# A change to a kernel

A Trainium2 kernel in raw Bass. Each change is traced through the code before it is run; then its result is given, and at the end why.

## The inputs

From the reference program:

~~~python
kernel_name = 'mk_adj_preln_d1_adj_r2_b7f4cd'
_drawn_inputs = setup_inputs
def setup_inputs(seed: int=0):
    np.random.seed(seed)
    _w = jnp.asarray
    def _rec_inputs():
        import jax
        import jax.numpy as jnp
        _gk = jax.random.key(seed)
        x = -0.0005207 + 1.001 * jax.random.normal(jax.random.fold_in(_gk, 1), (4096, 128), jnp.float32)
        _a = jax.random.bernoulli(jax.random.fold_in(_gk, 2), 0.00195312, (4096, 4096))
        _a = jnp.logical_or(_a, jnp.swapaxes(_a, -1, -2))
        _a = jnp.logical_or(_a, jnp.eye(4096, dtype=bool))
        _af = _a.astype(jnp.float32)
        adj = _af
        return (x, adj)
    x, adj = _rec_inputs()
    def _L0_gnn_setup():
        import jax, jax.numpy as jnp
        import numpy as np
        N = 4096
        EMB = 128
        EDGE_P = 0.004
        LN_EPS = 1e-05
        def _layernorm(h, g, b):
            mu = jnp.mean(h, axis=-1, keepdims=True)
            var = jnp.mean(jnp.square(h - mu), axis=-1, keepdims=True)
            return (h - mu) * jax.lax.rsqrt(var + LN_EPS) * g + b
        key = jax.random.key(seed)
        ks = jax.random.split(key, 10)
        x = jax.random.normal(ks[0], (N, EMB), dtype=jnp.float32)
        adj = (jax.random.uniform(ks[1], (N, N)) < EDGE_P).astype(jnp.float32)
        adj = jnp.fill_diagonal(adj, 1.0, inplace=False)
        s = 1.0 / np.sqrt(EMB)
        W1 = jax.random.normal(ks[2], (EMB, EMB), dtype=jnp.float32) * s
        b1 = jax.random.normal(ks[3], (EMB,), dtype=jnp.float32) * s
        W2 = jax.random.normal(ks[4], (EMB, EMB), dtype=jnp.float32) * s
        b2 = jax.random.normal(ks[5], (EMB,), dtype=jnp.float32) * s
        W3 = jax.random.normal(ks[6], (EMB, EMB), dtype=jnp.float32) * s
        b3 = jax.random.normal(ks[7], (EMB,), dtype=jnp.float32) * s
        ones = jnp.ones((EMB,), jnp.float32)
        zeros = jnp.zeros((EMB,), jnp.float32)
        return {'x': x, 'adj': adj, 'W1': W1, 'b1': b1, 'W2': W2, 'b2': b2, 'W3': W3, 'b3': b3, 'g1': ones, 'be1': zeros, 'g2': ones, 'be2': zeros, 'g3': ones, 'be3': zeros}
    _L0_gnn_all = _L0_gnn_setup()
    _L0_gnn_in = {k: v for k, v in _L0_gnn_all.items() if k in ('W1', 'b1', 'W2', 'b2', 'W3', 'b3', 'g1', 'be1', 'g2', 'be2', 'g3', 'be3')}
    del _L0_gnn_all
    return {'x': x, 'adj': adj, 'L0_gnn_W1': _L0_gnn_in['W1'], 'L0_gnn_b1': _L0_gnn_in['b1'], 'L0_gnn_W2': _L0_gnn_in['W2'], 'L0_gnn_b2': _L0_gnn_in['b2'], 'L0_gnn_W3': _L0_gnn_in['W3'], 'L0_gnn_b3': _L0_gnn_in['b3'], 'L0_gnn_g1': _L0_gnn_in['g1'], 'L0_gnn_be1': _L0_gnn_in['be1'], 'L0_gnn_g2': _L0_gnn_in['g2'], 'L0_gnn_be2': _L0_gnn_in['be2'], 'L0_gnn_g3': _L0_gnn_in['g3'], 'L0_gnn_be3': _L0_gnn_in['be3']}
def setup_inputs(seed=0):
    import zlib
    import numpy as np
    out = dict(_drawn_inputs(seed))
    spreads = {'L0_gnn_g1': (1.0, 0.2),
     'L0_gnn_be1': (0.0, 0.1),
     'L0_gnn_g2': (1.0, 0.2),
     'L0_gnn_be2': (0.0, 0.1),
     'L0_gnn_g3': (1.0, 0.2),
     'L0_gnn_be3': (0.0, 0.1)}
    factors = {}
    for name, (base, spread) in spreads.items():
        noise = np.random.default_rng([zlib.crc32(name.encode()), seed]).standard_normal(out[name].shape)
        drawn = base * np.exp(spread * noise) if base else spread * noise
        out[name] = jnp.asarray(drawn.astype(out[name].dtype))
    for name, factor in factors.items():
        out[name] = (out[name] * factor).astype(out[name].dtype)
    return out
~~~

## The kernel

This version passes the check below. Parts that the changes do not touch are left out, as marked.

~~~python
from contextlib import ExitStack
import concourse.bass as bass
from concourse import mybir
FP32 = mybir.dt.float32
FP16 = mybir.dt.float16
FP8 = mybir.dt.float8e4
I32 = mybir.dt.int32
ALU = mybir.AluOpType
ACT = mybir.ActivationFunctionType
AX = mybir.AxisListType
P = 128
N = 4096
E = 128
T = N // P
CW = 512
NC = N // CW
TC = CW // P
LAYERS = 3
EPS = 1e-5
HS_SCALE = 4096.0
ACT_SHARE = ("act", "dve", "act", "dve", "act")
UNIT = 2048
SLOTS = 4
UPPER = [(k, c, min(UNIT, N - c)) for k in range(T) for c in range(k * P, N, UNIT)]
UPPER_OF = [[u for u, (kk, _, _) in enumerate(UPPER) if kk == k] for k in range(T)]
LUNIT = 1024
LSLOTS = 2
LOWER = [(k, c, min(LUNIT, k * P - c)) for k in range(T) for c in range(0, k * P, LUNIT)]
PARTS = 16
NA = 6
XPARTS = 4
USES, USES_OF = [("xT", 0, 0, "act"), ("h1", 0, 0, "dve")], []
_mirrors = 0
for _k in range(T):
    _first = len(USES)
    for _j in range(0, _k, TC):
        USES.append(("mirror", _j, min(TC, _k - _j), ACT_SHARE[_mirrors % len(ACT_SHARE)]))
        _mirrors += 1
    if _k // TC + 1 < NC:
        if _k % TC == 1:
            USES.insert(_first, ("xT", _k // TC + 1, 0, "act"))
        if _k % TC == 2:
            USES.insert(_first, ("h1", _k // TC + 1, 0, "dve"))
    USES_OF.append(list(range(_first, len(USES))))
def reads(engine, use):
    return sum(u[3] == engine for u in USES[:use + 1])
ITEMS = [(l, c, c * TC, TC) for l in range(LAYERS) for c in range(NC)]
_l, _c, _t, _n = ITEMS.pop()
ITEMS += [(_l, _c, _t, _n // 2), (_l, _c - 2, _t + _n // 2, _n // 2)]
LAST = 2 * NC
PACE, N_LAG, H_LAG = 12, 29, 33
WIDE = 4
FIRST_AT = [0] * NA + [(q - NA + 1) * T for q in range(NA, NC)]
FIRST_AT += [(NC - NA + max(WIDE, q - NC + 1)) * T for q in range(NC, LAST)]
FIRST_AT += [FIRST_AT[-1] + max(2, q - LAST + 1) * T for q in range(LAST, len(ITEMS))]
BACK_AT = []
for _q, _f in enumerate(FIRST_AT):
    _at = max(_f + 3, BACK_AT[-1] + (PACE if _q < LAST else 4) if BACK_AT else 0)
    if 0 < _q < LAST and BACK_AT[-1] + N_LAG <= _at:
        _at = max(_at, BACK_AT[-1] + H_LAG + 1)
    BACK_AT.append(_at)
RUNS = [[0]]
for _q in range(1, LAST):
    if BACK_AT[_q] > BACK_AT[_q - 1] + H_LAG:
        RUNS.append([])
    RUNS[-1].append(_q)
EV_UPPER = 0
EV_LOWER = EV_UPPER + len(UPPER)
EV_DIAG = EV_LOWER + len(LOWER)
EV_LO = EV_DIAG + NC
EV_END = EV_LO + LAYERS * T
VERIFY_STEP, VERIFY_RUN, VERIFY_LAST = 1, [18, 4, 4, 2], 7
_NORM = ["y", "stats", "moments", "variance", "rstd", "centred"]
_NEXT = ["n_transposed", "nT_copied", "projected", "h", "h_kept", "h_scaled", "hs_stored"]
_LAYER = ["row_transposed", "rowT_copied", "summed", "dinv_fetched", "residual_fetched", "scaled"]
STEPS = ([["row_summed", "dinv_found", "dinv_kept"] + _NORM + ["n"] + _NEXT]
         + [_LAYER + _NORM + ["gained", "n"] + _NEXT] * (LAYERS - 1)
         + [_LAYER + _NORM + ["gained", "n", "result"]])
def tile_begins(stage, i):
    return i * len(STEPS[stage]) + (1 + T * sum(len(STEPS[s]) for s in range(stage)))
def after(stage, i, step):
    return tile_begins(stage, i) + (STEPS[stage].index(step) + 1)
def general_sync(nc, sp, m):
    for stage in range(LAYERS + 1):
        with sp.Fori(0, T) as i:
            sp.wait_ge(m.step, tile_begins(stage, i))
            sp.dma_start(m.row[:, :], m.adj[bass.ts(i, P), :]).then_inc(m.row_in, 16)
            if stage in (0, LAYERS):
                sp.dma_start(m.xt[:, :], m.x[bass.ts(i, P), :]).then_inc(m.x_in, 16)
            if stage == LAYERS:
                sp.wait_ge(m.step, after(stage, i, "result"))
                sp.dma_start(m.out[bass.ts(i, P), :], m.result[:, :]).then_inc(m.stored, 16)
    sp.wait_ge(m.stored, 16 * T)
def general_tensor(nc, pe, m):
    for stage in range(LAYERS + 1):
        with pe.Fori(0, T) as i:
            if stage:
                pe.wait_ge(m.row_in, (i + (stage * T + 1)) * 16)
                for k in range(T):
                    last = nc.tensor.transpose(m.bank[k // TC][:, (k % TC) * P:(k % TC + 1) * P],
                                               m.row[:, k * P:(k + 1) * P], m.ident[:, :])
                last.then_inc(m.step, 1)
                pe.wait_ge(m.step, after(stage, i, "rowT_copied"))
                for k in range(T):
                    last = nc.tensor.matmul(m.bank[0][:, 0:E], m.rowT[:, k, :], m.hs[(stage - 1) % 2][:, k, :],
                                            start=(k == 0), stop=(k == T - 1))
                last.then_inc(m.step, 1)
            if stage < LAYERS:
                pe.wait_ge(m.step, after(stage, i, "n"))
                nc.tensor.transpose(m.bank[1][:, 0:P], m.n[:, :], m.ident[:, :]).then_inc(m.step, 1)
                pe.wait_ge(m.step, after(stage, i, "nT_copied"))
                nc.tensor.matmul(m.bank[2][:, 0:E], m.nT[:, :], m.w[:, stage, :], start=True,
                                 stop=True).then_inc(m.step, 1)
def general_scalar(nc, act, m):
    for stage in range(LAYERS + 1):
        with act.Fori(0, T) as i:
            if stage:
                act.wait_ge(m.step, after(stage, i, "row_transposed"))
                for c in range(NC):
                    last = nc.scalar.activation(m.rowT[:, c * TC:(c + 1) * TC, :], m.tiles(m.bank[c][:, :]), ACT.Copy)
                last.then_inc(m.step, 1)
            if stage < LAYERS:
                act.wait_ge(m.step, after(stage, i, "n_transposed"))
                nc.scalar.activation(m.nT[:, :], m.bank[1][:, 0:P], ACT.Copy).then_inc(m.step, 1)
def general_pool(nc, pool, m):
    for stage in range(LAYERS + 1):
        with pool.Fori(0, T) as i:
            if stage == 0:
                pool.wait_ge(m.step, after(stage, i, "row_summed"))
                nc.gpsimd.tensor_tensor(m.dinv_i[:, :], m.rowsum_i[:, :], m.mhalf[:, 0:1], ALU.pow).then_inc(m.step, 1)
            pool.wait_ge(m.step, after(stage, i, "moments"))
            nc.gpsimd.tensor_tensor(m.var[:, :], m.mv[:, 1:2], m.eps[:, :], ALU.add).then_inc(m.step, 1)
            pool.wait_ge(m.step, after(stage, i, "variance"))
            nc.gpsimd.tensor_tensor(m.rstd[:, :], m.var[:, :], m.mhalf[:, 0:1], ALU.pow).then_inc(m.step, 1)
def general_vector(nc, dve, m):
    def carry():
        nc.vector.memset(m.carrier[:, :], 0.0)
    nc.vector.memset(m.eps[:, :], EPS).then_inc(m.step, 1)
    for stage in range(LAYERS + 1):
        with dve.Fori(0, T) as i:
            def then(ins, step):
                ins.then_inc(m.step, 1)
                dve.wait_ge(m.step, after(stage, i, step))
            if stage:
# ... lines 145 to 148 left out
                then(nc.vector.tensor_copy(m.res_i[:, :], m.res[:, bass.ds(i, 1), :]), "residual_fetched")
                then(nc.vector.tensor_scalar(m.y[:, :], m.bank[0][:, 0:E], m.dinv_i[:, :], 0.0, ALU.mult, ALU.max),
                     "scaled")
                then(nc.vector.tensor_tensor(m.y[:, :], m.y[:, :], m.res_i[:, :], ALU.add), "y")
            else:
                dve.wait_ge(m.x_in, (i + 1) * 16)
                dve.wait_ge(m.row_in, (i + 1) * 16)
# ... lines 156 to 184 left out
def build(nc, x, adj, w, b, g, be, out):
# ... lines 186 to 189 left out
    with ctx:
        def sb(name, shape, dt):
            return ctx.enter_context(nc.sbuf_tensor(name, shape, dt))
        def sem(name):
            return ctx.enter_context(nc.semaphore(name))
# ... lines 195 to 226 left out
        xT = adj8[:, T - 5:T - 4, :].rearrange("p a n -> p (a n)").bitcast(FP32).rearrange("p (s n) -> p s n", n=CW)
# ... lines 228 to 231 left out
        def tiles_of(t):
            return t[:, :].rearrange("p (t e) -> p t e", e=E)
        def slots(first, n, width):
            return room[:, first:first + n * width].rearrange("p (s n) -> p s n", n=width)
# ... lines 236 to 242 left out
        bank = [ctx.enter_context(nc.psum_tensor(f"bank{i}", [P, CW], FP32)) for i in range(NC)]
        def tiles(ap):
            return ap.rearrange("p (t e) -> p t e", e=E)
# ... lines 246 to 256 left out
        spare_filled = sem("spare_filled")
        read_by = {"act": sem("spare_read_act"), "dve": sem("spare_read_dve")}
        parts_zero = sem("parts_zero")
        diag_ps = sem("diag_ps")
# ... lines 261 to 298 left out
        def place(cols):
            first = taken[0]
            taken[0] += cols
            return adj8[:, :, :].rearrange("p t n -> p (t n)").bitcast(FP32)[:, first:taken[0]]
# ... lines 303 to 309 left out
        m.res, m.dinv, m.ident, m.mhalf = nres, dinv, ident, mhalf
        m.w, m.b, m.g, m.be, m.bank, m.tiles = w_sb, b_bc, g_bc, be_bc, bank, tiles
        m.step = sem("general_step")
        m.row_in = sem("general_row_in")
        m.x_in = sem("general_x_in")
        m.stored = sem("general_stored")
        def unless_clean(eng):
            eng.wait_ge(clean_ok, 1)
            verdict = eng.alloc_register()
            eng.reg_load(verdict, clean[0:1, 0:1])
            return eng.If_eq(verdict, 0)
        block = ctx.enter_context(nc.Block())
        @block.sync
        def _(sp):
            for u, (k, c0, width) in enumerate(UPPER):
                if u >= SLOTS:
                    sp.wait_ge(converted, u - SLOTS + 1)
                    sp.wait_ge(checked, u - SLOTS + 1)
                sp.dma_start(stage[:, u % SLOTS, 0:width],
                             adj_v[k, :, c0:c0 + width]).then_inc(slot_in[u % SLOTS], 16)
            for v, (k, c0, width) in enumerate(LOWER):
                if v == 0:
                    sp.wait_ge(converted, len(UPPER))
                    sp.wait_ge(checked, len(UPPER))
                if v >= LSLOTS:
                    sp.wait_ge(verified, v - LSLOTS + 1)
                sp.dma_start(lstage[:, v % LSLOTS, 0:width],
                             adj_v[k, :, c0:c0 + width]).then_inc(lslot_in[v % LSLOTS], 16)
            for q in range(LAST, len(ITEMS)):
                _, _, t0, nt = ITEMS[q]
                sp.wait_ge(n_ok, q + 1)
                sp.dma_start(out_v[:, t0:t0 + nt, :], nres[:, t0:t0 + nt, :]).then_inc(out_done, 16)
            sp.wait_ge(out_done, 16 * (len(ITEMS) - LAST))
            with unless_clean(sp):
                general_sync(nc, sp, m)
        @block.gpsimd
        def _(pool):
            steps = [0]
            def chain(ins):
                steps[0] += 1
                ins.then_inc(pool_step, 1)
                pool.wait_ge(pool_step, steps[0])
            nc.gpsimd.memset(ident[:, :], 0.0).then_inc(ident_0, 1)
            nc.gpsimd.memset(mhalf[:, :], -0.5)
            nc.gpsimd.memset(rs_part[:, :, :], 0.0).then_inc(parts_zero, 1)
            nc.gpsimd.memset(ones[:, :], 1.0)
            pool.wait_ge(ident_0, 1)
            nc.gpsimd.affine_select(out=ident[:, :], in_=ident[:, :], compare_op=ALU.not_equal, fill=1.0,
                                    base=0, pattern=[[-1, P]], channel_multiplier=1).then_inc(ident_ok, 1)
            pool.wait_ge(ident_ok, 1)
            def rstd_of_x(i):
                pool.wait_ge(mv0_ok, i + 1)
                chain(nc.gpsimd.tensor_scalar(var0[:, :], mv0[:, :, 1], EPS, None, ALU.add))
                nc.gpsimd.tensor_tensor(rstd0[:, i * TC:(i + 1) * TC], var0[:, :], mhalf[:, :],
                                        ALU.pow).then_inc(rstd0_ok, 1)
            rstd_of_x(0)
            for k in range(T):
                if k % TC == 0 and k // TC + 1 < NC:
                    rstd_of_x(k // TC + 1)
                pool.wait_ge(converted, UPPER_OF[k][-1] + 1)
                if k:
                    for engine in ("act", "dve"):
                        pool.wait_ge(read_by[engine], reads(engine, USES_OF[k][-1]))
                width = PARTS // 2
                while width > 1:
                    chain(nc.gpsimd.tensor_tensor(rs_part[:, k, 0:width], rs_part[:, k, 0:width],
                                                  rs_part[:, k, width:2 * width], ALU.add))
                    width //= 2
                chain(nc.gpsimd.tensor_tensor(rowsum[:, k:k + 1], rs_part[:, k, 0:1], rs_part[:, k, 1:2], ALU.add))
                chain(nc.gpsimd.tensor_tensor(dinv[:, k:k + 1], rowsum[:, k:k + 1], mhalf[:, 0:1], ALU.pow))
                nc.gpsimd.tensor_scalar(dinv_in[:, k:k + 1], dinv[:, k:k + 1], HS_SCALE, None,
                                        ALU.mult).then_inc(dinv_ok, 1)
            nc.gpsimd.tensor_scalar(dinv_out[:, :], dinv[:, :], 1.0 / HS_SCALE, None, ALU.mult).then_inc(dout_ok, 1)
            def shift(q):
                l, _, t0, nt = ITEMS[q]
                pool.wait_ge(zg_ok, q + 1)
                nc.gpsimd.tensor_tensor(nres[:, t0:t0 + nt, :], tiles(yb[:, q % 2, :])[:, 0:nt, :],
                                        be_bc[:, l:l + 1, :].to_broadcast([P, nt, E]), ALU.add).then_inc(n_ok, 1)
            for q in range(len(ITEMS)):
                l, _, _, nt = ITEMS[q]
                if q == LAST:
                    pool.wait_ge(acc_done, LAST)
                    pool.dma_start(xb, x_v).then_inc(x_again, 16)
                    pool.wait_ge(x_again, 16)
                    nc.gpsimd.tensor_tensor(xb, xb, be_bc[:, LAYERS - 1:LAYERS, :].to_broadcast([P, T, E]),
                                            ALU.add).then_inc(xb_ok, 1)
                pool.wait_ge(mv_ok, q + 1)
                if q >= 2:
                    pool.wait_ge(z_ok, q - 1)
                chain(nc.gpsimd.tensor_scalar(vare[:, q % 2, 0:nt], mv[:, q % 2, 0:nt, 1], EPS, None, ALU.add))
                last = nc.gpsimd.tensor_tensor(rstd[:, q % 2, 0:nt], vare[:, q % 2, 0:nt], mhalf[:, 0:nt], ALU.pow)
                if q < LAST:
                    chain(last)
                    pool.wait_ge(nmean_ok, q + 1)
                    last = nc.gpsimd.tensor_tensor(nmr[:, q % 2, :], nmean[:, q % 2, :], rstd[:, q % 2, :], ALU.mult)
                last.then_inc(rstd_ok, 1)
                if q < LAST:
                    shift(q)
            with unless_clean(pool):
                general_pool(nc, pool, m)
        @block.scalar
        def _(act):
            tx = T // XPARTS
            for i in range(XPARTS):
                act.dma_start(x_sb[:, i * tx:(i + 1) * tx, :], x_v[:, i * tx:(i + 1) * tx, :]).then_inc(x_in[i], 16)
                if i == 0:
                    for l in range(LAYERS):
                        act.dma_start(w_sb[:, l, :], w[l]).then_inc(params_in, 16)
                        act.dma_start(b_bc[:, l, :], b[l].partition_broadcast(P)).then_inc(params_in, 16)
                        act.dma_start(g_bc[:, l, :], g[l].partition_broadcast(P)).then_inc(params_in, 16)
                        act.dma_start(be_bc[:, l, :], be[l].partition_broadcast(P)).then_inc(params_in, 16)
            def convert(u):
                k, c0, width = UPPER[u]
                act.wait_ge(slot_in[u % SLOTS], 16 * (u // SLOTS + 1))
                nc.scalar.activation(adj8[:, k, c0:c0 + width], stage[:, u % SLOTS, 0:width], ACT.Copy,
                                     accum_out=rs_part[:, k, u - UPPER_OF[k][0]:u - UPPER_OF[k][0] + 1],
                                     saturate=False).then_inc(converted, 1)
            def read_spare(use, k):
                kind, i, n, engine = USES[use]
                if engine != "act":
                    return
                act.wait_ge(spare_filled, use + 1)
                src = bank[NA + use % 2]
                if kind == "xT":
                    if i >= 2:
                        act.wait_ge(h1_ok, i - 1)
                    nc.scalar.activation(xT[:, i % 2, :], src[:, :], ACT.Copy).then_inc(read_by["act"], 1)
                else:
                    nc.scalar.activation(adj8[:, k, i * P:(i + n) * P], src[:, 0:n * P], ACT.Copy,
                                         accum_out=rs_part[:, k, 2 + i // TC:3 + i // TC],
                                         saturate=False).then_inc(read_by["act"], 1)
            def high_1(k):
                act.wait_ge(dinv_ok, k + 1)
                act.wait_ge(h1_ok, k // TC + 1)
                nc.scalar.activation(hs_a[:, k, 0, :], nres[:, k, :], ACT.Copy,
                                     scale=dinv_in[:, k:k + 1]).then_inc(hi1_ok, 1)
            act.wait_ge(parts_zero, 1)
            read_spare(0, 0)
            for k in range(T):
                if k == T - 5:
                    act.wait_ge(h1_ok, NC)
                uses, units = USES_OF[k], UPPER_OF[k]
                half = (len(uses) + 1) // 2
                convert(units[0])
                for use in uses[:half]:
                    read_spare(use, k)
                if k:
                    high_1(k - 1)
                for u in units[1:]:
                    convert(u)
                for use in uses[half:]:
                    read_spare(use, k)
            high_1(T - 1)
            def relu_out(q):
                _, bk, _, nt = ITEMS[q]
                act.wait_ge(acc_done, q + 1)
                if q == 0:
                    act.wait_ge(checked, len(UPPER))
                if q >= 2:
                    act.wait_ge(back_ps, q - 1)
                nc.scalar.activation(reluT[:, q % 2, 0:nt * P], bank[bk][:, 0:nt * P], ACT.Relu).then_inc(relu_ok, 1)
            def standardise(q):
                act.wait_ge(rstd_ok, q + 1)
                y = tiles(yb[:, q % 2, :])
                for t in range(TC):
                    last = nc.scalar.activation(y[:, t, :], y[:, t, :], ACT.Identity, bias=nmr[:, q % 2, t:t + 1],
                                                scale=rstd[:, q % 2, t:t + 1])
                last.then_inc(z_ok, 1)
            def copy_nT(q):
                act.wait_ge(nT_ps, q + 1)
                if q:
                    act.wait_ge(h_ps, q)
                nc.scalar.activation(nT[:, 0, :], bank[ITEMS[q][1]][:, :], ACT.Copy).then_inc(nT_ok, 1)
            def high(q):
                l, _, t0, nt = ITEMS[q]
                act.wait_ge(h_ok, q + 1)
                for t in range(nt):
                    k = t0 + t
                    last = nc.scalar.activation(hs_of[l + 1][:, k, 0, :], tiles(hb[:, 0, :])[:, t, :], ACT.Copy,
                                                scale=dinv_in[:, k:k + 1])
                last.then_inc(hi_ok, 1)
            for run in RUNS:
                ahead = 2 if run[0] == 0 else 1
                for q in run[:ahead]:
                    relu_out(q)
                for q in range(run[0], run[-1] + 3):
                    early = q in run and q + ahead in run and FIRST_AT[q + ahead] <= BACK_AT[q]
                    if early:
                        relu_out(q + ahead)
                    if q - 2 in run:
                        high(q - 2)
                    if q in run:
                        standardise(q)
                    if q + ahead in run and not early:
                        relu_out(q + ahead)
                    if q - 1 in run:
                        copy_nT(q - 1)
            for q in range(LAST, len(ITEMS)):
                relu_out(q)
            with unless_clean(act):
                general_scalar(nc, act, m)
        @block.vector
        def _(dve):
            def check(u):
                _, _, width = UPPER[u]
                dve.wait_ge(slot_in[u % SLOTS], 16 * (u // SLOTS + 1))
                if u >= 2:
                    dve.wait_ge(checked, u - 1)
                src = stage[:, u % SLOTS, 0:width]
                nc.vector.scalar_tensor_tensor(out=junk[:, u % 2, 0:width], in0=src, scalar=1.0, in1=src,
                                               op0=ALU.is_equal, op1=ALU.not_equal,
                                               accum_out=evidence[:, EV_UPPER + u:EV_UPPER + u + 1],
                                               saturate=False).then_inc(checked, 1)
            verifies = [0]
            def verify(n):
                for v in range(verifies[0], min(verifies[0] + n, len(LOWER))):
                    k, c0, width = LOWER[v]
                    dve.wait_ge(lslot_in[v % LSLOTS], 16 * (v // LSLOTS + 1))
                    src = lstage[:, v % LSLOTS, 0:width]
                    nc.vector.scalar_tensor_tensor(out=src, in0=src, scalar=1.0, in1=adj8[:, k, c0:c0 + width],
                                                   op0=ALU.mult, op1=ALU.not_equal,
                                                   accum_out=evidence[:, EV_LOWER + v:EV_LOWER + v + 1]
                                                   ).then_inc(verified, 1)
                verifies[0] = min(verifies[0] + n, len(LOWER))
            def verify_diagonal(d):
                dve.wait_ge(diag_ps, d + 1)
                if d:
                    dve.wait_ge(diag_ok, d)
                first = d * TC * (T + 1)
                own = adj8[:, :, :].rearrange("p t (s n) -> p (t s) n", n=P)[:, first:first + (TC - 1) * (T + 1) + 1:T + 1, :]
                nc.vector.scalar_tensor_tensor(out=diag_out, in0=tiles(bank[NC - 2 + d % 2][:, :]), scalar=1.0, in1=own,
                                               op0=ALU.mult, op1=ALU.not_equal,
                                               accum_out=evidence[:, EV_DIAG + d:EV_DIAG + d + 1],
                                               saturate=False).then_inc(diag_ok, 1)
            def norm_x(i):
# ... lines 545 to 552 left out
                for t in range(TC):
                    last = nc.vector.bn_aggr(mv0[:, t, :], st0[:, t, :])
                last.then_inc(mv0_ok, 1)
                dve.wait_ge(mv0_ok, i + 1)
                for t in range(TC):
                    xt = x_sb[:, i * TC + t, :]
                    last = nc.vector.tensor_scalar(xt, xt, mv0[:, t, 0:1], 0.0, ALU.subtract, ALU.max)
                last.then_inc(relu0_ok, 1)
            def h_1(i, src):
                dve.wait_ge(rstd0_ok, i + 1)
                for t in range(TC):
                    k = i * TC + t
                    last = nc.vector.scalar_tensor_tensor(out=nres[:, k, :], in0=tiles(src)[:, t, :],
                                                          scalar=rstd0[:, k:k + 1], in1=b_bc[:, 0, :],
                                                          op0=ALU.mult, op1=ALU.add)
                last.then_inc(h1_ok, 1)
            def read_spare(use, k):
                kind, i, n, engine = USES[use]
                if engine != "dve":
                    return
                dve.wait_ge(spare_filled, use + 1)
                src = bank[NA + use % 2]
                if kind == "h1":
                    h_1(i, src[:, :])
                    dve.wait_ge(h1_ok, i + 1)
                    nc.vector.memset(tick[:, :], 0.0).then_inc(read_by["dve"], 1)
                else:
                    nc.vector.tensor_scalar(adj8[:, k, i * P:(i + n) * P], src[:, 0:n * P], 0.0, 0.0, ALU.add, ALU.add,
                                            accum_out=rs_part[:, k, 2 + i // TC:3 + i // TC],
                                            saturate=False).then_inc(read_by["dve"], 1)
            def low_1(k):
                dve.wait_ge(hi1_ok, k + 1)
                nc.vector.scalar_tensor_tensor(out=hs_a[:, k, 1, :], in0=nres[:, k, :], scalar=dinv_in[:, k:k + 1],
                                               in1=hs_a[:, k, 0, :], op0=ALU.mult, op1=ALU.subtract,
                                               accum_out=evidence[:, EV_LO + k:EV_LO + k + 1]).then_inc(lo1_ok, 1)
            dve.wait_ge(ident_ok, 1)
            nc.vector.tensor_copy(ident8[:, :], ident[:, :], saturate=False).then_inc(const_ok, 1)
            dve.wait_ge(parts_zero, 1)
            norm_x(0)
            dve.wait_ge(params_in, 16 * 4 * LAYERS)
            read_spare(1, 0)
            for k in range(T):
                if k == T - 5:
                    dve.wait_ge(read_by["act"], reads("act", USES_OF[k][0] - 1))
                uses, units = USES_OF[k], UPPER_OF[k]
                half = (len(uses) + 1) // 2
                check(units[0])
                for use in uses[:half]:
                    read_spare(use, k)
                if k:
                    low_1(k - 1)
                for u in units[1:]:
                    check(u)
                for use in uses[half:]:
                    read_spare(use, k)
                if k % TC == 0 and k // TC + 1 < NC:
                    norm_x(k // TC + 1)
            low_1(T - 1)
            dve.wait_ge(dout_ok, 1)
            def residual(q):
                l, bk, t0, nt = ITEMS[q]
                dve.wait_ge(back_ps, q + 1)
                if 2 <= q < LAST:
                    dve.wait_ge(n_ok, q - 1)
                y = tiles(yb[:, q % 2, :])
                for t in range(nt):
                    k = t0 + t
                    last = nc.vector.scalar_tensor_tensor(out=y[:, t, :], in0=tiles(bank[bk][:, :])[:, t, :],
                                                          scalar=dinv_out[:, k:k + 1], in1=nres[:, k, :],
                                                          op0=ALU.mult, op1=ALU.add)
# ... lines 623 to 632 left out
                last.then_inc(mv_ok, 1)
                if q < LAST:
                    dve.wait_ge(mv_ok, q + 1)
                    nc.vector.tensor_scalar(nmean[:, q % 2, :], mv[:, q % 2, :, 0], -1.0, None,
                                            ALU.mult).then_inc(nmean_ok, 1)
            def gain(q):
                l, _, _, nt = ITEMS[q]
                y = tiles(yb[:, q % 2, :])[:, 0:nt, :]
                dve.wait_ge(z_ok, q + 1)
                nc.vector.tensor_tensor(y, y, g_bc[:, l:l + 1, :].to_broadcast([P, nt, E]), ALU.mult).then_inc(zg_ok, 1)
# ... lines 643 to 655 left out
            def bias(q):
                l, bk, _, nt = ITEMS[q]
                dve.wait_ge(h_ps, q + 1)
                if q:
                    dve.wait_ge(lo_ok, q)
                nc.vector.tensor_tensor(tiles(hb[:, 0, :]), tiles(bank[bk][:, :]),
                                        b_bc[:, l + 1:l + 2, :].to_broadcast([P, nt, E]), ALU.add).then_inc(h_ok, 1)
            def low(q):
# ... lines 664 to 674 left out
                last.then_inc(lo_ok, 1)
            for n, run in enumerate(RUNS):
                for q in range(run[0], run[-1] + 3):
                    if q in run:
                        residual(q)
                    if q - 2 in run:
                        bias(q - 2)
                    if q - 1 in run:
                        gain(q - 1)
                    if q - 2 in run:
                        low(q - 2)
                    verify(VERIFY_STEP)
                    if q in run and NC <= q < NC + NC // 2:
                        verify_diagonal(2 * (q - NC))
                        verify_diagonal(2 * (q - NC) + 1)
                verify(VERIFY_RUN[n])
            for q in range(LAST, len(ITEMS)):
                residual(q)
                result(q)
                verify(VERIFY_LAST)
                if q == len(ITEMS) - 4:
                    verify(len(LOWER))
                    dve.wait_ge(verified, len(LOWER))
                    dve.wait_ge(lo_ok, LAST)
                    dve.wait_ge(diag_ok, NC)
                    nc.vector.tensor_scalar(evidence[:, EV_LO:EV_END], evidence[:, EV_LO:EV_END], 0.0, None,
                                            ALU.mult).then_inc(ev_step, 1)
                    dve.wait_ge(ev_step, 1)
                    nc.vector.tensor_reduce(ev_sum[:, :], evidence[:, :], AX.X, ALU.add).then_inc(ev_step, 1)
                if q == len(ITEMS) - 3:
                    dve.wait_ge(ev_ps, 1)
                    nc.vector.tensor_scalar(clean[:, :], bank[0][0:1, 0:1], 0.0, None, ALU.is_equal).then_inc(clean_ok, 1)
            with unless_clean(dve):
                dve.wait_ge(out_done, 16 * (len(ITEMS) - LAST))
                general_vector(nc, dve, m)
        @block.tensor
        def _(pe):
            def fill_spare(use, k):
                kind, i, n, _ = USES[use]
                if use >= 2:
                    engine = USES[use - 2][3]
                    pe.wait_ge(read_by[engine], reads(engine, use - 2))
                dst = bank[NA + use % 2]
                if kind == "xT":
                    pe.wait_ge(relu0_ok, i + 1)
                    for t in range(TC):
                        last = nc.tensor.transpose(dst[:, t * P:(t + 1) * P], x_sb[:, i * TC + t, :], ident[:, :])
                elif kind == "h1":
                    xT_use = USES.index(("xT", i, 0, "act"))
                    pe.wait_ge(read_by["act"], reads("act", xT_use))
                    for t in range(TC):
                        last = nc.tensor.matmul(dst[:, t * E:(t + 1) * E], xT[:, i % 2, t * P:(t + 1) * P],
                                                w_sb[:, 0, :], start=True, stop=True)
                else:
                    pe.wait_ge(converted, UPPER_OF[i + n - 1][-1] + 1)
                    for t in range(n):
                        last = nc.tensor.matmul(dst[:, t * P:(t + 1) * P], adj8[:, i + t, k * P:(k + 1) * P],
                                                ident8[:, :], start=True, stop=True)
                last.then_inc(spare_filled, 1)
            def product(q, k, part):
                l, bk, t0, nt = ITEMS[q]
                last = nc.tensor.matmul(bank[bk][:, 0:nt * P], hs_of[l][:, k, part, :],
                                        adj8[:, k, t0 * P:(t0 + nt) * P],
                                        start=(k == 0 and part == 0), stop=(k == T - 1 and part == 1))
                if k == T - 1 and part == 1:
                    last.then_inc(acc_done, 1)
            def accumulate(qs, k):
                for part in range(2):
                    for q in qs:
                        product(q, k, part)
            def diagonal(d):
                if d == 0:
                    pe.wait_ge(lo_ok, NC)
                if d >= 2:
                    pe.wait_ge(diag_ok, d - 1)
                for t in range(TC):
                    k = d * TC + t
                    last = nc.tensor.matmul(bank[NC - 2 + d % 2][:, t * P:(t + 1) * P], adj8[:, k, k * P:(k + 1) * P],
                                            ident8[:, :], start=True, stop=True)
                last.then_inc(diag_ps, 1)
            def back(q):
                _, bk, _, nt = ITEMS[q]
                pe.wait_ge(relu_ok, q + 1)
                for t in range(nt):
                    last = nc.tensor.transpose(bank[bk][:, t * P:(t + 1) * P], reluT[:, q % 2, t * P:(t + 1) * P],
                                               ident[:, :])
                last.then_inc(back_ps, 1)
            def transpose_n(q):
                _, bk, t0, nt = ITEMS[q]
                pe.wait_ge(n_ok, q + 1)
                for t in range(nt):
                    last = nc.tensor.transpose(bank[bk][:, t * P:(t + 1) * P], nres[:, t0 + t, :], ident[:, :])
                last.then_inc(nT_ps, 1)
            def project(q):
                l, bk, _, nt = ITEMS[q]
                pe.wait_ge(nT_ok, q + 1)
                for t in range(nt):
                    last = nc.tensor.matmul(bank[bk][:, t * E:(t + 1) * E], nT[:, 0, t * P:(t + 1) * P],
                                            w_sb[:, l + 1, :], start=True, stop=True)
                last.then_inc(h_ps, 1)
            pe.wait_ge(ident_ok, 1)
            fill_spare(0, 0)
            pe.wait_ge(params_in, 16 * 4 * LAYERS)
            fill_spare(1, 0)
            pe.wait_ge(const_ok, 1)
            for k in range(T + 2):
                uses = USES_OF[k] if k < T else []
                if k < 2:
                    for use in uses:
                        fill_spare(use, k)
                    continue
                pe.wait_ge(lo1_ok, k - 1)
                slots_at = [n * 2 * NA // max(1, len(uses)) for n in range(len(uses))]
                n_mm = 0
                for part in range(2):
                    for q in range(NA):
                        for use, at in zip(uses, slots_at):
                            if at == n_mm:
                                fill_spare(use, k)
                        product(q, k - 2, part)
                        n_mm += 1
            due = {}
            for q in range(len(ITEMS) - 1):
                due.setdefault(BACK_AT[q], []).append((back, q))
                if q < LAST:
                    due.setdefault(BACK_AT[q] + N_LAG, []).append((transpose_n, q))
                    due.setdefault(BACK_AT[q] + H_LAG, []).append((project, q))
            for d in range(NC):
                due.setdefault(BACK_AT[NC + d // 2] + 1, []).append((diagonal, d))
            g = 0
            def products(qs, k):
                nonlocal g
                accumulate(qs, k)
                for _ in qs:
                    g += 1
                    for step, q in due.pop(g, ()):
                        step(q)
            for q in range(NA, NC):
                if q == NA:
                    for engine in ("act", "dve"):
                        pe.wait_ge(read_by[engine], reads(engine, len(USES)))
                for k in range(T):
                    products([q], k)
            for e in range(NC):
                pe.wait_ge(lo_ok, e + 1)
                for k in range(e * TC, (e + 1) * TC):
                    if e:
                        products(list(range(NC, NC + min(e, WIDE))), k)
                if e < WIDE:
                    for k in range((e + 1) * TC):
                        products([NC + e], k)
            for q in range(NC + WIDE, LAST):
                if ITEMS[q][1] == NC - 2:
                    pe.wait_ge(diag_ok, NC)
                for k in range(T):
                    products([q], k)
            for k in range(T):
                if k % TC == 0:
                    pe.wait_ge(lo_ok, NC + k // TC + 1)
                products([LAST, LAST + 1], k)
            for q in range(LAST + 2, len(ITEMS)):
                if q == len(ITEMS) - 2:
                    pe.wait_ge(ev_step, 2)
                    nc.tensor.matmul(bank[0][0:1, 0:1], ev_sum[:, :], ones[:, :], start=True,
                                     stop=True).then_inc(ev_ps, 1)
                if q == len(ITEMS) - 1:
                    pe.wait_ge(y_ok, q - 2)
                for k in range(T):
                    products([q], k)
# ... lines 844 to 847 left out
_PARAMS = ["W", "b", "g", "be"]
def kernel(**inputs):
# ... lines 850 to 855 left out
    for name in ["x", "adj"] + [f"L0_gnn_{p}{l + 1}" for p in _PARAMS for l in range(LAYERS)]:
        a = _np.ascontiguousarray(inputs[name])
        arrays[f"in_{name}"] = a
        aps[name] = nc.dram_tensor(f"in_{name}", a.shape, _mybir.dt.from_np(a.dtype), kind="ExternalInput").ap()
    out = nc.dram_tensor("out_0", (N, E), _mybir.dt.float32, kind="ExternalOutput").ap()
# ... lines 861 to 865 left out
~~~

## The check

Each version is built for the chip and then run in the instruction-level simulator with its race detector on. The run must end, and the outputs must be finite and agree with the reference within bounds. A version can fail by a data race, a semaphore race, a deadlock, NaN or inf, wrong values, a read of memory that it has not written, or a refusal by the build. The simulator fills memory that was never written with NaN and refuses most reads of bytes that still belong to an earlier tile. The race detector takes semaphore waits and drains, with what follows from them, as order. Queue order serves between TensorE's matmuls and transposes, except in the row-tile case below; on another engine it does not order a compute instruction's write after an earlier compute instruction's read, whatever the distance. It also counts as data races, when nothing orders them, two engines on one PSUM bank and 32-partition quadrant, reads included; two matmuls from different row tiles of one tiling mode into one bank and quadrant; and two Pool instructions in which different Q7 cores both read or both write the same 16 partitions, the cores being counted from each operand's start partition. A wait on an engine's compute instruction covers its earlier compute instructions. Most reads of SBUF or PSUM bytes last written under another tensor's name are refused, padding included.

## Change 1, to the kernel above

~~~diff
--- before.py
+++ after.py
@@ -27,20 +27,26 @@
 LSLOTS = 2
 LOWER = [(k, c, min(LUNIT, k * P - c)) for k in range(T) for c in range(0, k * P, LUNIT)]
 PARTS = 16
-NA = 6
+NA = 5
 XPARTS = 4
-USES, USES_OF = [("xT", 0, 0, "act"), ("h1", 0, 0, "dve")], []
+SPARE = NC - NA
+AHEAD = 5
+USES, USES_OF, LAST_MIRROR = [("xT", 0, 0, "act"), ("h1", 0, 0, "dve")], [], [None] * T
+_left = [(k, j) for k in range(T) for j in range(0, k, TC)]
 _mirrors = 0
 for _k in range(T):
     _first = len(USES)
-    for _j in range(0, _k, TC):
-        USES.append(("mirror", _j, min(TC, _k - _j), ACT_SHARE[_mirrors % len(ACT_SHARE)]))
-        _mirrors += 1
     if _k // TC + 1 < NC:
         if _k % TC == 1:
-            USES.insert(_first, ("xT", _k // TC + 1, 0, "act"))
+            USES.append(("xT", _k // TC + 1, 0, "act"))
         if _k % TC == 2:
-            USES.insert(_first, ("h1", _k // TC + 1, 0, "dve"))
+            USES.append(("h1", _k // TC + 1, 0, "dve"))
+    for _to, _j in list(_left):
+        if _to == _k or (len(USES) - _first < AHEAD and _to < T - 5 and _j + TC <= min(_k, _to)):
+            _left.remove((_to, _j))
+            LAST_MIRROR[_to] = len(USES)
+            USES.append(("mirror", (_to, _j), min(TC, _to - _j), ACT_SHARE[_mirrors % len(ACT_SHARE)]))
+            _mirrors += 1
     USES_OF.append(list(range(_first, len(USES))))
 def reads(engine, use):
     return sum(u[3] == engine for u in USES[:use + 1])
@@ -369,7 +375,8 @@
                 pool.wait_ge(converted, UPPER_OF[k][-1] + 1)
                 if k:
                     for engine in ("act", "dve"):
-                        pool.wait_ge(read_by[engine], reads(engine, USES_OF[k][-1]))
+                        if reads(engine, LAST_MIRROR[k]):
+                            pool.wait_ge(read_by[engine], reads(engine, LAST_MIRROR[k]))
                 width = PARTS // 2
                 while width > 1:
                     chain(nc.gpsimd.tensor_tensor(rs_part[:, k, 0:width], rs_part[:, k, 0:width],
@@ -429,12 +436,13 @@
                 if engine != "act":
                     return
                 act.wait_ge(spare_filled, use + 1)
-                src = bank[NA + use % 2]
+                src = bank[NA + use % SPARE]
                 if kind == "xT":
                     if i >= 2:
                         act.wait_ge(h1_ok, i - 1)
                     nc.scalar.activation(xT[:, i % 2, :], src[:, :], ACT.Copy).then_inc(read_by["act"], 1)
                 else:
+                    k, i = i
                     nc.scalar.activation(adj8[:, k, i * P:(i + n) * P], src[:, 0:n * P], ACT.Copy,
                                          accum_out=rs_part[:, k, 2 + i // TC:3 + i // TC],
                                          saturate=False).then_inc(read_by["act"], 1)
@@ -571,12 +579,13 @@
                 if engine != "dve":
                     return
                 dve.wait_ge(spare_filled, use + 1)
-                src = bank[NA + use % 2]
+                src = bank[NA + use % SPARE]
                 if kind == "h1":
                     h_1(i, src[:, :])
                     dve.wait_ge(h1_ok, i + 1)
                     nc.vector.memset(tick[:, :], 0.0).then_inc(read_by["dve"], 1)
                 else:
+                    k, i = i
                     nc.vector.tensor_scalar(adj8[:, k, i * P:(i + n) * P], src[:, 0:n * P], 0.0, 0.0, ALU.add, ALU.add,
                                             accum_out=rs_part[:, k, 2 + i // TC:3 + i // TC],
                                             saturate=False).then_inc(read_by["dve"], 1)
@@ -711,10 +720,10 @@
         def _(pe):
             def fill_spare(use, k):
                 kind, i, n, _ = USES[use]
-                if use >= 2:
-                    engine = USES[use - 2][3]
-                    pe.wait_ge(read_by[engine], reads(engine, use - 2))
-                dst = bank[NA + use % 2]
+                if use >= SPARE:
+                    engine = USES[use - SPARE][3]
+                    pe.wait_ge(read_by[engine], reads(engine, use - SPARE))
+                dst = bank[NA + use % SPARE]
                 if kind == "xT":
                     pe.wait_ge(relu0_ok, i + 1)
                     for t in range(TC):
@@ -726,6 +735,7 @@
                         last = nc.tensor.matmul(dst[:, t * E:(t + 1) * E], xT[:, i % 2, t * P:(t + 1) * P],
                                                 w_sb[:, 0, :], start=True, stop=True)
                 else:
+                    k, i = i
                     pe.wait_ge(converted, UPPER_OF[i + n - 1][-1] + 1)
                     for t in range(n):
                         last = nc.tensor.matmul(dst[:, t * P:(t + 1) * P], adj8[:, i + t, k * P:(k + 1) * P],
~~~

### Trace

1. The hunks in order.
   - Constants: `NA` goes 6 to 5, `SPARE = 3`, `AHEAD = 5`. `USES` is rebuilt so that mirrors may be made ahead of their row, each carrying `(to, j)`. `LAST_MIRROR` is new. `FIRST_AT`, `BACK_AT` and `RUNS` are unedited but depend on `NA`.
   - Pool: the row wait now uses `LAST_MIRROR[k]`, on the `read_by` semaphores.
   - ACT `read_spare`: bank `NA + use % SPARE` (5, 6, 7), and `k, i = i`.
   - DVE `read_spare`: the same two edits.
   - PE `fill_spare`: a reuse distance of 3, the same banks, and `k, i = i` for mirrors.

2. The `USES` list by hand.
   - k=0 adds nothing. k=1 gives xT(1) and (1,0). k=2 gives h1(1) and (2,0). k=3 gives (3,0).
   - k=4 gives (4,0), (5,0), (6,0), (7,0), (8,0), which is five. k=5 gives xT(2), (5,4), (9,0), (10,0), (11,0).
   - Could a row be left unfinished at its own k? `_to == _k` is unconditional, so row k is complete by iteration k.
   - Could `USES_OF[k]` be empty for k≥1? The last group of a row has `_j + TC >= _to`, while an early trip needs `_j + TC <= _k < _to`. That group always stays for k = to, so the list is never empty and `LAST_MIRROR[k]` is set.

3. Are the blocks an early mirror reads converted? It reads `adj8[:, i + t, k * P:(k + 1) * P]` with rows up to j+3 < the current k. `pe.wait_ge(converted, UPPER_OF[i + n - 1][-1] + 1)` covers those rows, and row r's units reach column N, so the column of a later row is included. ACT converts those rows in earlier iterations, so this wait does not stall.

4. Do early mirrors overwrite aliased bytes? `xT` lies in row T-5 = 27 of `adj8`. `_to < T - 5` keeps early writes to rows up to 26. For k≥27 the guards `h1_ok, NC` on ACT and `read_by["act"]` on DVE still stand before the uses. Other placements are in left-out lines; the printed ones do not meet rows 0..26.

5. Row sums. The accumulator goes to `rs_part[:, k, 2 + i // TC]` with k the target row, which is a distinct column for each mirror. The memset is ordered by `parts_zero`. Pool folds row k after `converted` for row k and after both `read_by` counts up to `LAST_MIRROR[k]`. Use 0 is ACT and use 1 is DVE, so both counts are at least 1 and no wait is skipped. PE's `product(q, k - 2, part)` stands behind `lo1_ok`, which follows `hi1_ok` and `dinv_ok`, and hence these waits. The row is whole when it is read.

6. Spare banks. `fill_spare(use)` waits for the reader of use-3, which held the same bank. Products in this phase use banks 0..4 only. Before q=5 the tensor queue waits for all reads of both engines, which frees banks 5, 6 and 7. With `2 * NA` = 10 matmul slots and 8 uses at k=31, `slots_at` is at most 8, so every fill is issued. No conflict appears in the first phase.

7. The derived schedule, recomputed.
   - `FIRST_AT` for q=0..4 is 0; q=5: 32, q=6: 64, q=7: 96. For q=8..11 it is (3+4)*32 = 224.
   - `BACK_AT`: q0 3, q1 15, q2 27, q3 39, q4 51, q5 max(35, 63) = 63, q6 max(67, 75) = 75, q7 max(99, 87) = 99. The `N_LAG` test fails throughout 0..7 (for q7: 75+29 = 104 > 99).
   - q8 is 227, then 239, 251, 263, 275, 291, 325, 359.
   - `RUNS` is [0..7], [8..13], [14], [15]: four runs, which matches the four entries of `VERIFY_RUN`.

8. The PE counter g after the first phase: q=5 takes g 1..32, q=6 takes 33..64, q=7 takes 65..96. So `acc_done` reaches 8 only with the product at g=96. Inside that stretch fall back(6) at 75, transpose_n(4) at 51+29 = 80, project(4) at 51+33 = 84, and transpose_n(5) at 92.

9. ACT's order in run 0, with `ahead = 2`. After relu_out 0 and 1:
   - q=0: `FIRST_AT[2]` 0 <= 3, early: relu_out(2), standardise(0).
   - q=1: early: relu_out(3), standardise(1), copy_nT(0).
   - q=2: early: relu_out(4), high(0), standardise(2), copy_nT(1).
   - q=3: `FIRST_AT[5]` 32 <= 39, early: relu_out(5), high(1), standardise(3), copy_nT(2).
   - q=4: `FIRST_AT[6]` 64 <= 51 is false: high(2), standardise(4), relu_out(6), copy_nT(3).
   - q=5: `FIRST_AT[7]` 96 <= 63 is false: high(3), standardise(5), relu_out(7), copy_nT(4).

10. Does q=4 stall? relu_out(6) needs `acc_done` 7 (g=64) and `back_ps` 5 (g=51). copy_nT(3) follows and feeds project(3) at g=72. 64 comes before 72, so PE gets past it.

11. Does q=5 stall? relu_out(7) executes `act.wait_ge(acc_done, q + 1)`, that is 8, available only at g=96. The next ACT item, copy_nT(4), is the one that raises `nT_ok` to 5. PE after product g=84 runs project(4): `pe.wait_ge(nT_ok, q + 1)` = 5. PE cannot issue products 85..96 until that passes, and ACT cannot reach copy_nT(4) until product 96 finishes. That is a closed cycle.

12. Could anything else break the cycle? `acc_done` is raised only in `product` at k=T-1, part 1, one per item, so eight need q=7 complete. `nT_ok` is raised only by `copy_nT`, in ACT queue order. relu_out(7) occurs only at this point, since `run[:ahead]` gives just 0 and 1. Each queue blocks at its own wait.

13. A cross-check with the version before. There `FIRST_AT[7]` was 64 and `BACK_AT[5]` 63, so relu_out(7) also stood before copy_nT(4), but it needed only g=64, ahead of project(4) at g=84. The third leftover item moves the need to g=96, past 84. That removes the slack.

14. Is PE certain to reach g=84? back(5) at 63 needs relu 6 times; back(6) at 75 needs relu_out(6), issued in q=4. transpose_n(4) at 80 needs `n_ok` 5, from standardise(4), gain(4) and shift(4). gain(4) is in DVE trip q=5 after residual(5) (g=63) and bias(3) (project(3), g=72). All come before 80. Nothing stops earlier, and project(4) is reached.

15. Remaining place: the diagonals fall at `BACK_AT[8 + d // 2] + 1`, the last at 264, before q=14 takes bank 6 at g=289. That is consistent, though never reached.

16. Weighing: the first phase, with its new mirrors and three banks, shows no race or unwritten read in the printed lines. The cycle between `acc_done` 8 and `nT_ok` 5 holds on every schedule, as both queues are in program order at these waits. The forecast is a hang during layer 0's leftover products, with PE at project(4) and ACT at relu_out(7).

Verdict before the run: it deadlocks (chance of passing: 3 in 100).

### Result

The version deadlocked.

~~~text
DeadlockException: Deadlock detected!
simulate(): machine quiescent with 41 timeline(s) still parked — deadlock:
  core 0 I-1003: parked on SemWait { wait: SyncWait { sync_type: semaphore, id: 144, ant_name: Some("zg_ok"), wait_mode: sem_ge_imm, wait_value: Some(6), wait_reg: None }, receive_overhead_ns: 35 }
  core 0 I-1711: parked on SemWait { wait: SyncWait { sync_type: semaphore, id: 135, ant_name: Some("acc_done"), wait_mode: sem_ge_imm, wait_value: Some(8), wait_reg: None }, receive_overhead_ns: 4 }
  core 0 I-205: parked on SemWait { wait: SyncWait { sync_type: semaphore, id: 117, ant_name: Some("verified"), wait_mode: sem_ge_imm, wait_value: Some(7), wait_reg: None }, receive_overhead_ns: 0 }
  core 0 I-2693: parked on SemWait { wait: SyncWait { sync_type: semaphore, id: 148, ant_name: Some("h_ps"), wait_mode: sem_ge_imm, wait_value: Some(5), wait_reg: None }, receive_overhead_ns: 11 }
  core 0 I-5205: parked on SemWait { wait: SyncWait { sync_type: semaphore, id: 147, ant_name: Some("nT_ok"), wait_mode: sem_ge_imm, wait_value: Some(5), wait_reg: None }, receive_overhead_ns: 29 }
[cut]
~~~

## Trying a fix

Step 11 found it: `acc_done` 8 is `relu_out(7)`, `nT_ok` 5 is `project(4)`; `h_ps` 5 and `zg_ok` 6 wait behind. The message is cut. Lookahead 1 puts `copy_nT(4)` first; always swapping would block `back(13)` at 291 before `transpose_n(11)` at 292.

~~~diff
--- before.py
+++ after.py
@@ -498,5 +498,5 @@
                 last.then_inc(hi_ok, 1)
             for run in RUNS:
-                ahead = 2 if run[0] == 0 else 1
+                ahead = 1
                 for q in run[:ahead]:
                     relu_out(q)
~~~

ACT now runs `relu_out(6)`, `copy_nT(4)`, then `relu_out(7)` before `copy_nT(5)`. `acc_done` 8 comes with product 96, and `project(5)` is popped only after that product, so the order is tight but open. Earlier items hold too: `relu_out(3)` follows `transpose_n(0)` at 32 and serves `back(3)` at 39. Later runs keep their order. Left-out lines and races after the old stop remain the risk, which is modest. Chance of passing: 87 in 100.

The patched version passed the check.

The pass confirms that with a lookahead of 1 the layer-0 steps run to the end, the tight order at product 96 included; the patched version was not run on a chip. The patch cures the fault, since the cycle is gone. It gives up issuing `relu_out` two items ahead in run 0. By the schedule of steps 7 to 9, moving only `relu_out(7)` behind `copy_nT(4)` would also open the cycle and keep that lead elsewhere (not run).

## Why change 1 failed

A queue parked at a wait issues nothing behind it, so a wait must not stand ahead of a step that its own producer needs first. The code gives this rule. Before the change, the product that `relu_out(7)` awaited came ahead of `project(4)`, which kept the same ACT order safe. The Trainium skill's hang page lists unsatisfiable waits as a cause of hangs, so a chip would hang too (not run).

The trace in hindsight. The forecast was right. Step 11 decided it, resting on the schedule of steps 7 to 9, and the parked values confirm both ends of the cycle. The values on DVE and Pool fit step 14's account.

Step 4 rested in part on left-out placement lines. The patched version keeps the ahead-of-row mirrors, the three spare banks and the `LAST_MIRROR` waits. Its pass settles the open doubts of steps 3 to 6 for the checker.

To carry over. When a bank or item count moves derived schedule constants, recompute for each engine the product count that every wait needs. Then check that no wait for a late product stands ahead of a step that the tensor queue needs earlier.
